# A change to a kernel

A Trainium2 kernel in raw Bass. Each change is traced through the code before it is run; then its result is given, and at the end why.

## The inputs

From the reference program:

~~~python
kernel_name = 'mk_xattn_ffn_d1_seqx_r8_d9a661'
~~~

The reference program's inputs, by name, type and shape:

~~~text
x: float32 [2, 512, 128]
ctx_1024: float32 [2, 32, 128]
L0_xattn_Wq: float32 [128, 128]
L0_xattn_Wk: float32 [128, 128]
L0_xattn_Wv: float32 [128, 128]
L0_xattn_Wo: float32 [128, 128]
L0_xattn_bo: float32 [128]
L0_ffn_centroids: float32 [8, 128]
L0_ffn_gamma: float32 [8, 128]
L0_ffn_beta: float32 [8, 128]
L0_ffn_W1: float32 [8, 512, 128]
L0_ffn_b1: float32 [8, 512]
L0_ffn_W2: float32 [8, 128, 512]
L0_ffn_b2: float32 [8, 128]
~~~

## The kernel

This version passes the check below. Parts that the changes do not touch are left out, as marked.

~~~python
from contextlib import ExitStack
import concourse.bass as bass
from concourse import mybir
F32 = mybir.dt.float32
BF16 = mybir.dt.bfloat16
I32 = mybir.dt.int32
ALU = mybir.AluOpType
ACT = mybir.ActivationFunctionType
X = mybir.AxisListType.X
P = 128
B, T, D = 2, 512, 128
TB = T // P
NT = B * TB
KV = 32
H, HD = 16, 8
HC = P // KV
C = H // HC
E, F = 8, 512
FC = F // P
EPS = 1e-5
SCALE = float(HD) ** -0.5
NEG = -1e37
NS = NT + E - 1
ROW = D + 3
LANES = 4
WARM = 5
VW = HC * HD + HC
YW = D + E
STOK = (0, 1, 5)
NOBODY = 4096
PA = dict(wk=0, ctx=128, wv=192, wq=320)
PA_W = 448
PB = dict(wo=0, wot=128, cen=256, gam=264, bet=272, b1=280, bo=312)
PB_W = 313
CF = dict(ident=0, gap=128, center=136, hmask=264, vmask=280, ones=312, desc=316, code=324, expert=332, slot=340, row=356)
CF_W = 357
CB = dict(ident=0, before=128, ones=256, spread=384, causal=896, lane=1024)
CB_W = 1152
def xattn_moe(nc, x, xt, pa, pb, cf, cb, b2, w1, w2, out):
    rows = nc.dram_tensor("token_rows", [B * T, ROW], F32, kind="Internal").ap()
# ... lines 41 to 44 left out
    with ctx:
        def sb(name, shape, dt=F32):
            return ctx.enter_context(nc.sbuf_tensor(name, shape, dt))
        def sem(name):
            return ctx.enter_context(nc.semaphore(name))
# ... lines 50 to 52 left out
        pbs = sb("pbs", [P, PB_W])
        cfs = sb("cfs", [P, CF_W])
        cbw = sb("cbw", [P, CB_W], mybir.dt.uint16)
        cbs = cbw[:, :].bitcast(BF16)
        b2s = sb("b2s", [1, E * D])
        w1s = sb("w1s", [P, E, F])
        w2s = sb("w2s", [P, E, FC * D])
        b2b = sb("b2b", [P, E, D])
        b1t = pbs[:, PB["b1"]:PB["b1"] + E * FC].rearrange("p (e c) -> p e c", e=E)
        ident = cfs[:, 0:P]
        identb = cbs[:, 0:P]
        identc = cfs[:, 0:YW]
# ... lines 65 to 77 left out
        xnt = sb("xnt", [P, NT * P])
# ... lines 79 to 82 left out
        rden = sb("rden", [P, B, TB * C, HC])
        o = sb("o", [P, B, T])
        ot = sb("ot", [P, B, T])
        st2 = sb("st2", [P, NT, 6])
        mv2 = sb("mv2", [P, NT, 2])
        u2 = sb("u2", [P, B, 2, TB])
        sd2 = sb("sd2", [P, B, 2, TB])
        r2 = sb("r2", [P, B, 2, TB])
# ... lines 91 to 94 left out
        oh = sb("oh", [P, NT + 1, E], BF16)
        pay = sb("pay", [P, NT, ROW])
        cnt = sb("cnt", [P, 2, E], I32)
        onesf = sb("onesf", [P, E])
        end = sb("end", [P, 2, E])
        mine = sb("mine", [P, NT, E])
        rank = sb("rank", [P, NT], I32)
        low = sb("low", [P, NT], I32)
        high = sb("high", [P, NT], I32)
        row_oh = sb("row_oh", [P, NT, P], BF16)
        base = sb("base", [P, NT, E])
        first_slot = sb("first_slot", [P, NT])
# ... lines 107 to 123 left out
        fin = sb("fin", [P, NS, D])
        ps = ctx.enter_context(nc.psum_tensor("ps", [P, 8, 512], F32))
        def sems(names):
            return [sem(n) for n in names.split()]
        s_x = [sem(f"s_x{b}") for b in range(B)]
        s_pa, s_pb, s_cf, s_cb, s_xt, s_b2, s_w1, s_w2 = sems("s_pa s_pb s_cf s_cb s_xt s_b2 s_w1 s_w2")
        s_blank, s_const, s_bcast, s_ctx4, s_kt, s_kblk, s_v4p, s_v4, s_vones = sems(
            "s_blank s_const s_bcast s_ctx4 s_kt s_kblk s_v4p s_v4 s_vones")
        s_cent, s_cents, s_woc, s_wocs, s_m, s_ms, s_xb = sems("s_cent s_cents s_woc s_wocs s_m s_ms s_xb")
        s_ve, s_sd, s_xn, s_xnt, s_xnts = sems("s_ve s_sd s_xn s_xnt s_xnts")
        s_stok, s_max, s_split, s_nmt, s_nmts = sems("s_stok s_max s_split s_nmt s_nmts")
        s_st, s_exp, s_pv, s_o, s_ot, s_ots, s_y = sems("s_st s_exp s_pv s_o s_ot s_ots s_y")
        s_oh, s_u2, s_sd2, s_nmr, s_paya, s_z, s_rank, s_row_oh, s_tile_oh, s_ids, s_idx, s_etab, s_written = sems(
            "s_oh s_u2 s_sd2 s_nmr s_paya s_z s_rank s_row_oh s_tile_oh s_ids s_idx s_etab s_written")
        s_zl = [sem(f"s_zl{j}") for j in range(LANES)]
        s_zt, s_zts, s_w1c, s_h, s_hs, s_hts, s_f, s_fb, s_fin, s_t2, s_out = sems(
            "s_zt s_zts s_w1c s_h s_hs s_hts s_f s_fb s_fin s_t2 s_out")
        s_dve = sem("s_dve")
        CREDIT = 2
        block = ctx.enter_context(nc.Block())
        @block.sync
        def _(sp):
            sp.dma_start(xs[:, 0:TB, :], x_tiles[0]).then_inc(s_x[0], 16)
            sp.dma_start(cfs[:, :], cf).then_inc(s_cf, 16)
            sp.dma_start(xs[:, TB:, :], x_tiles[1]).then_inc(s_x[1], 16)
            sp.dma_start(pbs[:, :], pb).then_inc(s_pb, 16)
            sp.dma_start(xts[:, :], xt).then_inc(s_xt, 16)
            sp.dma_start(cbw[:, :], cb).then_inc(s_cb, 16)
            sp.dma_start(b2s[:, :], b2).then_inc(s_b2, 16)
            sp.dma_start(w1s[:, :, :], w1).then_inc(s_w1, 16)
            sp.dma_start(w2s[:, :, :], w2).then_inc(s_w2, 16)
            for b in range(B):
                sp.wait_ge(s_paya, b + 1)
                sp.wait_ge(s_z, b + 1)
                sp.dma_start(row_tiles[b], pay[:, b * TB:(b + 1) * TB, :]).then_inc(s_written, 16)
        @block.gpsimd
        def _(pool):
            nc.gpsimd.memset(tiny[:, :], 1.0).then_inc(s_const, 1)
            nc.gpsimd.memset(oh[:, NT, :], 0.0)
            nc.gpsimd.memset(onesf[:, :], 1.0).then_inc(s_const, 1)
            pool.wait_ge(s_pa, 16)
            for b in range(B):
                c0 = PA["ctx"] + b * KV
                last = nc.gpsimd.tensor_copy(ctx4[:, b, :, :],
                                             pas[:, c0:c0 + KV].unsqueeze(1).to_broadcast([P, HC, KV]))
            last.then_inc(s_ctx4, 1)
            pool.wait_ge(s_cf, 16)
            nc.gpsimd.tensor_copy(v4[:, :, :, HC * HD:].rearrange("p b c h -> p (b c) h"),
                                  cfs[:, CF["ones"]:CF["ones"] + HC].unsqueeze(1).to_broadcast([P, B * C, HC])
                                  ).then_inc(s_vones, 1)
            nc.gpsimd.memset(zl[:, :, :], 0.0).then_inc(s_blank, 1)
            pool.wait_ge(s_b2, 16)
            nc.gpsimd.partition_broadcast(b2b[:, :, :].rearrange("p e d -> p (e d)"), b2s[0:1, :],
                                          channels=P).then_inc(s_bcast, 1)
            pool.wait_ge(s_blank, 1)
            pool.wait_ge(s_idx, 1)
            pool.wait_ge(s_written, 16 * B)
            def gather(n):
                if n >= LANES:
                    pool.wait_ge(s_zl[n % LANES], 16 * (n // LANES))
                    pool.wait_ge(s_zt, n - LANES + 1)
                    pool.wait_ge(s_t2, n - LANES + 1)
                nc.gpsimd.indirect_dma_start(
                    out=zl[:, n % LANES, :], out_offset=None,
                    in_=rows, in_offset=bass.IndirectOffsetOnAxis(ap=idx[:, n:n + 1], axis=0),
                    bounds_check=B * T - 1, oob_is_err=False).then_inc(s_zl[n % LANES], 16)
            def send(n):
                pool.wait_ge(s_fin, n + 1)
                nc.gpsimd.indirect_dma_start(
                    out=out_rows, out_offset=bass.IndirectOffsetOnAxis(ap=idx[:, n:n + 1], axis=0),
                    in_=fin[:, n, :], in_offset=None, bounds_check=B * T - 1, oob_is_err=False).then_inc(s_out, 16)
            for n in range(NS + 6):
                if n < NS:
                    gather(n)
                if n >= 6:
                    send(n - 6)
            pool.wait_ge(s_out, 16 * NS)
        @block.scalar
        def _(act):
            act.dma_start(pas[:, :], pa).then_inc(s_pa, 16)
            act.wait_ge(s_const, 1)
            nc.scalar.activation(tiny[:, 1:2], tiny[:, 0:1], ACT.Sqrt)
            def std(b):
                act.wait_ge(s_ve, b + 1)
                t = slice(b * TB, (b + 1) * TB)
                nc.scalar.activation(sd[:, t], ve[:, t], ACT.Sqrt).then_inc(s_sd, 1)
            std(0)
            act.wait_ge(s_cent, 1)
            nc.scalar.copy(cfs[:, CF["gap"]:CF["gap"] + E], ps[:, 0, 0:E]).then_inc(s_cents, 1)
            act.wait_ge(s_m, 1)
            nc.scalar.copy(ms[:, 0, :], ps[:, 6, :]).then_inc(s_ms, 1)
            act.wait_ge(s_xnt, 1)
            nc.scalar.copy(xnt[:, 0:T], ps[:, 2, :]).then_inc(s_xnts, 1)
            act.wait_ge(s_woc, 1)
            nc.scalar.copy(pbs[:, PB["cen"]:PB["cen"] + E], ps[:, 1, 0:E]).then_inc(s_wocs, 1)
            std(1)
            act.wait_ge(s_m, 2)
            nc.scalar.copy(ms[:, 1, :], ps[:, 7, :]).then_inc(s_ms, 1)
            act.wait_ge(s_xnt, 2)
            nc.scalar.copy(xnt[:, T:], ps[:, 3, :]).then_inc(s_xnts, 1)
            act.wait_ge(s_xt, 16)
            act.wait_ge(s_pb, 16)
            nc.scalar.activation(xts[:, :], xts[:, :], ACT.Identity, bias=pbs[:, PB["bo"]:PB["bo"] + 1]
                                 ).then_inc(s_xb, 1)
            nc.scalar.activation(tiny[:, 2:3], tiny[:, 0:1], ACT.Exp)
            for b in range(B):
                for c in range(C):
                    act.wait_ge(s_st, b * C + c + 1)
                    nc.scalar.activation(pt[:, b, c, :], ps[:, 2 + c % 2, :], ACT.Exp, scale=SCALE).then_inc(s_exp, 1)
            nc.scalar.activation(tiny[:, 1:2], tiny[:, 0:1], ACT.Sqrt)
            for b in range(B):
                act.wait_ge(s_ot, b + 1)
                nc.scalar.copy(ot[:, b, :], ps[:, b, :]).then_inc(s_ots, 1)
                act.wait_ge(s_u2, b + 1)
                nc.scalar.activation(sd2[:, b, :, :], u2[:, b, :, :], ACT.Sqrt).then_inc(s_sd2, 1)
                yb = 6 if b == 0 else 2
                act.wait_ge(s_nmr, b + 1)
                for k in range(TB):
                    last = nc.scalar.activation(pay[:, b * TB + k, 0:D],
                                                ps[:, yb + k // 2, (k % 2) * 256:(k % 2) * 256 + D], ACT.Identity,
                                                scale=r2[:, b, 1, k:k + 1], bias=nmr[:, b, k:k + 1])
                last.then_inc(s_z, 1)
            nc.scalar.activation(tiny[:, 3:4], tiny[:, 0:1], ACT.Sigmoid)
            act.wait_ge(s_etab, 1)
            act.wait_ge(s_w1, 16)
            def stage(n, par, lane, seen, e, later=True):
                if later:
                    act.wait_ge(s_h, n - 1)
                nc.scalar.copy(w1c[:, par, :], w1s[:, bass.ds(e, 1), :].rearrange("p a n -> p (a n)")
                               ).then_inc(s_w1c, 1)
                act.wait_ge(s_zl[lane], seen * 16 + 16)
                zrow = zl[:, lane, :]
                nc.scalar.activation(alpha[:, bass.ds(n, 1)], zrow[:, D + 2:D + 3], ACT.Sigmoid)
                nc.scalar.activation(t2[:, bass.ds(n, 1), :].rearrange("p a n -> p (a n)"), zrow[:, 0:D], ACT.Identity,
                                     scale=zrow[:, D:D + 1], bias=zrow[:, D + 1:D + 2]).then_inc(s_t2, 1)
            def relu(n, par):
                act.wait_ge(s_hs, n + 1 + CREDIT)
                act.wait_ge(s_f, n + 1)
                nc.scalar.activation(hts[:, par, :], hs[:, par, :], ACT.Relu).then_inc(s_hts, 1)
            regs = [act.alloc_register(name=f"act_end{k}") for k in range(3)]
            act.load(regs[0:2], etab[0:1, 0:2])
            act.load(regs[2:3], etab[0:1, NS - 1:NS])
            e_end = [act.snap(r, min_val=0, max_val=E - 1) for r in regs]
            for n in range(2):
                stage(n, n, n, 0, e_end[n], later=False)
            regs = [act.alloc_register(name=f"act_expert{k}") for k in range(4)]
            with act.Fori(0, 3) as i:
                act.load(regs, etab[0:1, bass.ds(i * 4 + 2, 4)])
                ee = [act.snap(r, min_val=0, max_val=E - 1) for r in regs]
                for j in range(4):
                    stage(i * 4 + 2 + j, j % 2, (2 + j) % LANES, i + (2 + j) // LANES, ee[j])
# ... lines 275 to 279 left out
        def _(dve):
            chain = [0]
            def ranks(b):
                return ps[:, 0 if b == 0 else 5, 0:TB * E].rearrange("p (t e) -> p t e", e=E)
            def link(ins):
                chain[0] += 1
                ins.then_inc(s_dve, 1)
                dve.wait_ge(s_dve, chain[0])
            def link_both(one, two):
                one.then_inc(s_dve, 1)
                two.then_inc(s_dve, 1)
                chain[0] += 2
                dve.wait_ge(s_dve, chain[0])
            def stats(b):
                dve.wait_ge(s_x[b], 16)
                for t in range(b * TB, (b + 1) * TB):
                    last = nc.vector.bn_stats(st[:, t, :], xs[:, t, :])
                link(last)
                for t in range(b * TB, (b + 1) * TB):
                    last = nc.vector.bn_aggr(mv[:, t, :], st[:, t, :])
                link(last)
                t = slice(b * TB, (b + 1) * TB)
                nc.vector.tensor_scalar(ve[:, t], mv[:, t, 1], EPS, None, ALU.add).then_inc(s_ve, 1)
            def normalise(b):
                dve.wait_ge(s_sd, b + 1)
                link(nc.vector.reciprocal(rs[:, b * TB:(b + 1) * TB], sd[:, b * TB:(b + 1) * TB]))
                for t in range(b * TB, (b + 1) * TB):
                    last = nc.vector.tensor_scalar(xn[:, t, :], xs[:, t, :], mv[:, t, 0:1], rs[:, t:t + 1],
                                                   ALU.subtract, ALU.mult)
                last.then_inc(s_xn, 1)
            def spread_keys(b):
                nc.vector.tensor_tensor(
                    kblk[:, b, :, :], ps[:, 4, b * KV:(b + 1) * KV].unsqueeze(1).to_broadcast([P, H, KV]),
                    cfs[:, CF["hmask"]:CF["hmask"] + H].unsqueeze(2).to_broadcast([P, H, KV]),
                    ALU.mult).then_inc(s_kblk, 1)
            stats(0)
            dve.wait_ge(s_cf, 16)
# ... lines 317 to 322 left out
            for b in range(B):
                nc.vector.tensor_tensor(
                    v4[:, b, :, 0:HC * HD], ps[:, 5, b * P:(b + 1) * P].rearrange("p (c n) -> p c n", c=C),
                    cfs[:, CF["vmask"]:CF["vmask"] + HC * HD].unsqueeze(1).to_broadcast([P, C, HC * HD]),
                    ALU.mult).then_inc(s_v4, 1)
            normalise(1)
            def head_max(b, k):
                n = b * TB + k
                dve.wait_ge(s_stok, n + 1)
                nc.vector.tensor_reduce(nm[:, b, k, :], ps[:, STOK[n % 3], :].rearrange("p (h k) -> p h k", h=H),
                                        X, ALU.max, negate=True).then_inc(s_max, 1)
            def split(b):
                dve.wait_ge(s_max, (b + 1) * TB)
                link(nc.vector.tensor_copy(nm2[:, b, :, 0, :], nm[:, b, :, :]))
                nc.vector.tensor_tensor(nm2[:, b, :, 1, :], nm[:, b, :, :], nm2[:, b, :, 0, :],
                                        ALU.subtract).then_inc(s_split, 1)
            def shift_rows(b):
                dve.wait_ge(s_nmt, b + 1)
                nc.vector.tensor_copy(nmt[:, b, :], ps[0:2 * H, 4, b * (T // 2):(b + 1) * (T // 2)].bitcast(BF16)
                                      ).then_inc(s_nmts, 1)
            for k in range(TB):
                head_max(0, k)
            split(0)
            head_max(1, 0)
            head_max(1, 1)
            shift_rows(0)
            head_max(1, 2)
            head_max(1, 3)
            split(1)
            shift_rows(1)
            for b in range(B):
                dve.wait_ge(s_pv, b + 1)
                pv = ps[:, 4:6, :].rearrange("p a (u n) -> p (a u) n", n=64)
                link(nc.vector.reciprocal(rden[:, b, :, :], pv[:, :, HC * HD:VW]))
                nc.vector.tensor_tensor(
                    o[:, b, :].rearrange("p (u h d) -> p u h d", h=HC, d=HD),
                    pv[:, :, 0:HC * HD].rearrange("p u (h d) -> p u h d", h=HC),
                    rden[:, b, :, :].unsqueeze(3).to_broadcast([P, TB * C, HC, HD]), ALU.mult).then_inc(s_o, 1)
                t = slice(b * TB, (b + 1) * TB)
                yb = 6 if b == 0 else 2
                ys = ps[:, yb:yb + 2, :].rearrange("p a (t n) -> p (a t) n", t=2)
                dve.wait_ge(s_y, b + 1)
                sc = ys[:, :, D:YW]
                descb = desc.unsqueeze(1).to_broadcast([P, TB, E])
                def stats2(k):
                    return nc.vector.bn_stats(st2[:, b * TB + k, :], ys[:, k, 0:D])
                link_both(nc.vector.tensor_reduce(mx[:, t], sc, X, ALU.max), stats2(0))
                link_both(nc.vector.tensor_tensor(top[:, 0, b, :, :], sc,
                                                  mx[:, t].unsqueeze(2).to_broadcast([P, TB, E]), ALU.is_equal),
                          stats2(1))
                link_both(nc.vector.tensor_tensor(top[:, 1, b, :, :], top[:, 0, b, :, :], descb, ALU.mult), stats2(2))
                link_both(nc.vector.tensor_reduce(mx2[:, t], top[:, 1, b, :, :], X, ALU.max), stats2(3))
                nc.vector.tensor_tensor(oh[:, t, :], descb, mx2[:, t].unsqueeze(2).to_broadcast([P, TB, E]),
                                        ALU.is_equal).then_inc(s_oh, 1)
                for k in range(TB):
                    last = nc.vector.bn_aggr(mv2[:, b * TB + k, :], st2[:, b * TB + k, :])
                link(last)
                nc.vector.tensor_scalar(u2[:, b, 0, :], mv2[:, t, 1], EPS, None, ALU.add)
                nc.vector.tensor_scalar(u2[:, b, 1, :], mv2[:, t, 1], 1.0 + EPS, EPS * EPS, ALU.mult,
                                        ALU.add).then_inc(s_u2, 1)
                def norm2():
                    dve.wait_ge(s_sd2, b + 1)
                    link(nc.vector.reciprocal(r2[:, b, :, :], sd2[:, b, :, :]))
                    nc.vector.scalar_tensor_tensor(nmr[:, b, :], mv2[:, t, 0], -1.0, r2[:, b, 1, :], ALU.mult,
                                                   ALU.mult).then_inc(s_nmr, 1)
                def payload():
                    nc.vector.scalar_tensor_tensor(pay[:, t, D], r2[:, b, 0, :], 1.0, sd2[:, b, 1, :], ALU.add,
                                                   ALU.mult)
                    nc.vector.tensor_copy(pay[:, t, D + 1], mv2[:, t, 0])
                    nc.vector.tensor_tensor(pay[:, t, D + 2], r2[:, b, 0, :], mx[:, t], ALU.mult).then_inc(s_paya, 1)
                def own_rank():
                    return nc.vector.tensor_tensor(mine[:, t, :], ranks(b), oh[:, t, :], ALU.mult)
                def whole_rank():
                    with nc.allow_low_precision("whole numbers below 2^11"):
                        return nc.vector.tensor_reduce(rank[:, t], mine[:, t, :], X, ALU.add)
                def row_of():
                    return nc.vector.tensor_scalar(low[:, t], rank[:, t], P - 1, None, ALU.bitwise_and)
                def row_onehot():
                    nc.vector.tensor_tensor(row_oh[:, t, :],
                                            cbs[:, CB["lane"]:CB["lane"] + P].unsqueeze(1).to_broadcast([P, TB, P]),
                                            low[:, t].unsqueeze(2).to_broadcast([P, TB, P]),
                                            ALU.is_equal).then_inc(s_row_oh, 1)
                if b == 0:
                    norm2()
                    payload()
                    dve.wait_ge(s_rank, 1)
                    link(own_rank())
                    link(whole_rank())
                    link(row_of())
                    row_onehot()
            dve.wait_ge(s_rank, 2)
            dve.wait_ge(s_const, 2)
            counts = ps[:, 5, TB * E:(TB + 1) * E]
            link_both(nc.vector.tensor_scalar(cnt[:, 0, :], counts, float(P - 1), None, ALU.add), own_rank())
            link_both(nc.vector.tensor_scalar(cnt[:, 1, :], cnt[:, 0, :], -P, None, ALU.bitwise_and), whole_rank())
            link_both(nc.vector.tensor_tensor_scan(end[:, 0, :], onesf[:, :], cnt[:, 1, :], 0.0, ALU.mult, ALU.add),
                      row_of())
            norm2()
            link_both(nc.vector.tensor_tensor(end[:, 1, :], end[:, 0, :], cnt[:, 1, :], ALU.subtract),
                      nc.vector.tensor_scalar(high[:, :], rank[:, :], -P, None, ALU.bitwise_and))
            row_onehot()
            link(nc.vector.tensor_tensor(base[:, :, :], oh[:, 0:NT, :],
                                         end[:, 1, :].unsqueeze(1).to_broadcast([P, NT, E]), ALU.mult))
            link(nc.vector.tensor_reduce(first_slot[:, :], base[:, :, :], X, ALU.add))
            link(nc.vector.tensor_tensor(tile[:, :], first_slot[:, :], high[:, :], ALU.add))
            link(nc.vector.tensor_tensor(tile_oh[:, :, :], tile[:, :].unsqueeze(2).to_broadcast([P, NT, NS]),
                                         cfs[:, CF["slot"]:CF["slot"] + NS].unsqueeze(1).to_broadcast([P, NT, NS]),
                                         ALU.is_equal))
            nc.vector.tensor_scalar(tile_code[:, 0, :, :], tile_oh[:, :, :], cfs[:, CF["row"]:CF["row"] + 1], None,
                                    ALU.mult)
            nc.vector.tensor_tensor(tile_code[:, 1, :, :], tile_oh[:, :, :],
                                    cfs[:, CF["code"]:CF["code"] + NT].unsqueeze(2).to_broadcast([P, NT, NS]),
                                    ALU.mult).then_inc(s_tile_oh, 1)
            payload()
            S1 = NS + 1
            link(nc.vector.tensor_tensor(ge[:, 0, :, :],
                                         cfs[:, CF["slot"]:CF["slot"] + S1].unsqueeze(2).to_broadcast([P, S1, E]),
                                         end[:, 0, :].unsqueeze(1).to_broadcast([P, S1, E]), ALU.is_ge))
            link(nc.vector.tensor_reduce(es[:, 0, :], ge[:, 0, :, :], X, ALU.add))
            link(nc.vector.tensor_scalar(es[:, 1, :], es[:, 0, :], float(E - 1), None, ALU.min))
            nc.vector.tensor_copy(etab[:, :], es[:, 1, :]).then_inc(s_etab, 1)
            dve.wait_ge(s_ids, 1)
            nc.vector.tensor_scalar(idx[:, :], ps[:, 4, 0:NS], float(NOBODY), None, ALU.add).then_inc(s_idx, 1)
            link(nc.vector.tensor_tensor(ge[:, 1, :, :], es[:, 1, :].unsqueeze(2).to_broadcast([P, S1, E]),
                                         cfs[:, CF["expert"]:CF["expert"] + E].unsqueeze(1).to_broadcast([P, S1, E]),
                                         ALU.is_equal))
            for k, name in ((2, "gam"), (3, "bet")):
                link(nc.vector.tensor_tensor(ge[:, k, :, :], ge[:, 1, :, :],
                                             pbs[:, PB[name]:PB[name] + E].unsqueeze(1).to_broadcast([P, S1, E]),
                                             ALU.mult))
                link(nc.vector.tensor_reduce((gsel if k == 2 else bsel)[:, :], ge[:, k, :, :], X, ALU.add))
            dve.wait_ge(s_bcast, 1)
            nc.vector.engine_nop().then_inc(s_zts, CREDIT)
            nc.vector.engine_nop().then_inc(s_hs, CREDIT)
            nc.vector.engine_nop().then_inc(s_fb, CREDIT)
            def scale_shift(n, par):
                dve.wait_ge(s_zt, n + 1)
                nc.vector.tensor_scalar(zts[:, par, :], ps[:, 6 + par, 0:P], gsel[:, bass.ds(n, 1)],
                                        bsel[:, bass.ds(n, 1)], ALU.mult, ALU.add).then_inc(s_zts, 1)
            def add_bias(n, par, e, later=True):
                dve.wait_ge(s_h, n + 1)
                if later:
                    dve.wait_ge(s_hts, n - 1)
                nc.vector.tensor_tensor(hs[:, par, :].rearrange("p (c n) -> p c n", c=FC),
                                        ps[:, par, :].rearrange("p (c n) -> p c n", c=FC),
                                        b1t[:, bass.ds(e, 1), :].rearrange("p a c -> p (a c)").unsqueeze(2)
                                        .to_broadcast([P, FC, P]), ALU.add).then_inc(s_hs, 1)
            def finish(n, par, e):
                dve.wait_ge(s_f, n + 1 + CREDIT)
                nc.vector.tensor_tensor(fb[:, par, :], ps[:, 4 + par, 0:D],
                                        b2b[:, bass.ds(e, 1), :].rearrange("p a n -> p (a n)"),
                                        ALU.add).then_inc(s_fb, 1)
                dve.wait_ge(s_t2, n + 1)
                dve.wait_ge(s_fb, n + 1 + CREDIT)
                nc.vector.scalar_tensor_tensor(fin[:, bass.ds(n, 1), :].rearrange("p a n -> p (a n)"), fb[:, par, :],
                                               alpha[:, bass.ds(n, 1)],
                                               t2[:, bass.ds(n, 1), :].rearrange("p a n -> p (a n)"),
                                               ALU.mult, ALU.add).then_inc(s_fin, 1)
            regs = [dve.alloc_register(name=f"dve_end{k}") for k in range(2 + NS - 12)]
            dve.load(regs[0:2], etab[0:1, 0:2])
# ... lines 483 to 501 left out
        def _(pe):
            mm = nc.tensor.matmul
            pe.wait_ge(s_pa, 16)
            mm(ps[:, 4, 0:B * KV], pas[:, 0:P], pas[:, PA["ctx"]:PA["ctx"] + B * KV],
               start=True, stop=True).then_inc(s_kt, 1)
            pe.wait_ge(s_cf, 16)
            pe.wait_ge(s_pb, 16)
            mm(ps[:, 0, 0:E], cfs[:, CF["center"]:CF["center"] + P], pbs[:, PB["cen"]:PB["cen"] + E],
               start=True, stop=True).then_inc(s_cent, 1)
            def fold_keys(b):
                pe.wait_ge(s_kblk, b + 1)
                mm(ps[:, 6 + b, :], pas[:, PA["wq"]:PA["wq"] + P], kblk[:, b, :, :].rearrange("p h k -> p (h k)"),
                   start=True, stop=True).then_inc(s_m, 1)
            def turn_x(b):
                pe.wait_ge(s_xn, b + 1)
                for k in range(TB):
                    last = nc.tensor.transpose(ps[:, 2 + b, k * P:(k + 1) * P], xn[:, b * TB + k, :], ident)
                last.then_inc(s_xnt, 1)
# ... lines 520 to 522 left out
            mm(ps[:, 1, 0:E], pbs[:, PB["wo"]:PB["wo"] + P], cfs[:, CF["gap"]:CF["gap"] + E],
               start=True, stop=True).then_inc(s_woc, 1)
            fold_keys(1)
            pe.wait_ge(s_ctx4, 1)
# ... lines 527 to 548 left out
            def shift_cols(b):
                pe.wait_ge(s_split, b + 1)
                for k in range(TB):
                    c0 = b * (T // 2) + k * 64
                    last = nc.tensor.transpose(ps[0:2 * H, 4, c0:c0 + 64].bitcast(BF16),
                                               nm2[:, b, k, :, :].rearrange("p a h -> p (a h)"), identb)
                last.then_inc(s_nmt, 1)
            def scores_t(b, c):
                n = b * C + c
                if n >= 2:
                    pe.wait_ge(s_exp, n - 1)
                pe.wait_ge(s_nmts, b + 1)
                bank = ps[:, 2 + c % 2, :]
                mm(bank, ms[:, b, c * P:(c + 1) * P], xnt[:, b * T:(b + 1) * T], start=True, stop=False)
                mm(bank[:, 0:KV], causal, identb[0:KV, 0:KV], start=False, stop=False)
                mm(bank, cbs[0:2 * H, CB["spread"] + c * P:CB["spread"] + (c + 1) * P], nmt[:, b, :],
                   start=False, stop=True).then_inc(s_st, 1)
            def weigh(b, c):
                pe.wait_ge(s_exp, b * C + c + 1)
                for k in range(TB):
                    u = k * C + c
                    last = mm(ps[:, 4 + u // 8, (u % 8) * 64:(u % 8) * 64 + VW], pt[:, b, c, k * P:(k + 1) * P],
                              v4[:, b, c, :], start=True, stop=True)
                if c == C - 1:
                    last.then_inc(s_pv, 1)
            def y_of(b, k):
                return ps[:, (6 if b == 0 else 2) + k // 2, (k % 2) * 256:(k % 2) * 256 + YW]
            def residual(b):
                for k in range(TB):
                    mm(y_of(b, k), xts[:, (b * TB + k) * P:(b * TB + k + 1) * P], identc, start=k % 2 == 0,
                       stop=False, skip_group_check=True)
            def turn_o(b):
                pe.wait_ge(s_o, b + 1)
                for k in range(TB):
                    last = nc.tensor.transpose(ps[:, b, k * P:(k + 1) * P], o[:, b, k * P:(k + 1) * P], ident)
                last.then_inc(s_ot, 1)
            def project(b):
                pe.wait_ge(s_ots, b + 1)
                for k in range(TB):
                    last = mm(y_of(b, k), ot[:, b, k * P:(k + 1) * P], wo_ext, start=False, stop=True,
                              skip_group_check=True)
                last.then_inc(s_y, 1)
            before = cbs[:, CB["before"]:CB["before"] + P]
            ones = cbs[:, CB["ones"]:CB["ones"] + P]
            def rank_batch_0():
                pe.wait_ge(s_oh, 1)
                out0 = ps[:, 0, 0:TB * E].rearrange("p (t e) -> p t e", e=E)
                last = mm(out0, before, oh[:, 0:TB, :], start=True, stop=False)
                for t in range(TB - 1):
                    last = mm(out0[:, t + 1:, :], ones, oh[:, t:t + 1, :].to_broadcast([P, TB - 1 - t, E]),
                              start=False, stop=t == TB - 2)
                last.then_inc(s_rank, 1)
            ranks1 = ps[:, 5, 0:(TB + 1) * E].rearrange("p (t e) -> p t e", e=E)
            def seed_ranks():
                pe.wait_ge(s_const, 2)
                for t in range(TB):
                    ins = mm(ranks1, ones, oh[:, t:t + 1, :].to_broadcast([P, TB + 1, E]), start=t == 0, stop=False)
                    if t == 0:
                        ins.then_inc(s_f, CREDIT)
# ... lines 608 to 623 left out
            pe.wait_ge(s_nmts, B)
            for c in range(C):
                scores_t(1, c)
                weigh(0, c)
            turn_o(0)
            weigh(1, 0)
            weigh(1, 1)
            project(0)
            weigh(1, 2)
            weigh(1, 3)
            residual(1)
            rank_batch_0()
            turn_o(1)
            seed_ranks()
            project(1)
            pe.wait_ge(s_oh, B)
            mm(ranks1, before, oh[:, TB:, :], start=False, stop=False)
            for t in range(TB, NT):
                last = mm(ranks1[:, t + 1 - TB:, :], ones, oh[:, t:t + 1, :].to_broadcast([P, NT - t, E]),
                          start=False, stop=t == NT - 1)
            last.then_inc(s_rank, 1)
            pe.wait_ge(s_row_oh, B)
            pe.wait_ge(s_tile_oh, 1)
            for t in range(NT):
                for part in range(2):
                    last = mm(ps[:, 4, 0:NS], row_oh[:, t, :], tile_code[:, part, t, :],
                              start=t + part == 0, stop=t == NT - 1 and part == 1)
            last.then_inc(s_ids, 1)
            for k in range(WARM):
                mm(ps[:, 1, :], cfs[:, 0:P], xnt[:, 0:T], start=True, stop=True)
            def turn(n, par, lane, seen):
                pe.wait_ge(s_zl[lane], seen * 16 + 16)
                pe.wait_ge(s_zts, n + 1)
                nc.tensor.transpose(ps[:, 6 + par, 0:P], zl[:, lane, 0:D], ident).then_inc(s_zt, 1)
            def first(n, par):
                pe.wait_ge(s_w1c, n + 1)
                pe.wait_ge(s_zts, n + 1 + CREDIT)
                pe.wait_ge(s_hs, n + 1)
                for c in range(FC):
                    last = mm(ps[:, par, c * P:(c + 1) * P], w1c[:, par, c * P:(c + 1) * P], zts[:, par, :],
                              start=True, stop=True)
                last.then_inc(s_h, 1)
            def second(n, par, e):
                pe.wait_ge(s_hts, n + 1)
                pe.wait_ge(s_fb, n + 1)
                for c in range(FC):
                    last = mm(ps[:, 4 + par, 0:D], hts[:, par, c * P:(c + 1) * P],
                              w2s[:, bass.ds(e, 1), c * D:(c + 1) * D].rearrange("p a n -> p (a n)"),
                              start=c == 0, stop=c == FC - 1)
                last.then_inc(s_f, 1)
            pe.wait_ge(s_etab, 1)
            pe.wait_ge(s_w2, 16)
            regs = [pe.alloc_register(name=f"pe_end{k}") for k in range(NS - 12)]
# ... lines 677 to 683 left out
            regs = [pe.alloc_register(name=f"pe_expert{k}") for k in range(4)]
            with pe.Fori(0, 3) as i:
                pe.load(regs, etab[0:1, bass.ds(i * 4, 4)])
                ee = [pe.snap(r, min_val=0, max_val=E - 1) for r in regs]
# ... lines 688 to 718 left out
def kernel(x, ctx_1024, L0_xattn_Wq, L0_xattn_Wk, L0_xattn_Wv, L0_xattn_Wo, L0_xattn_bo, L0_ffn_centroids,
# ... lines 720 to 724 left out
    def a(v):
        return np.asarray(v)
# ... lines 727 to 742 left out
    aps = [nc.dram_tensor(f"in_{k}", v.shape, mb.dt.from_np(v.dtype), kind="ExternalInput").ap()
           for k, v in arrays.items()]
    out = nc.dram_tensor("out", (B, T, D), mb.dt.float32, kind="ExternalOutput").ap()
# ... lines 746 to 749 left out
~~~

## The check

Each version is built for the chip and then run in the instruction-level simulator with its race detector on. The run must end, and the outputs must be finite and agree with the reference within bounds. A version can fail by a data race, a semaphore race, a deadlock, NaN or inf, wrong values, a read of memory that it has not written, or a refusal by the build. The simulator fills memory that was never written with NaN and refuses most reads of bytes that still belong to an earlier tile. The race detector takes semaphore waits and drains, with what follows from them, as order. Queue order serves between TensorE's matmuls and transposes, except in the row-tile case below; on another engine it does not order a compute instruction's write after an earlier compute instruction's read, whatever the distance. It also counts as data races, when nothing orders them, two engines on one PSUM bank and 32-partition quadrant, reads included; two matmuls from different row tiles of one tiling mode into one bank and quadrant; and two Pool instructions in which different Q7 cores both read or both write the same 16 partitions, the cores being counted from each operand's start partition. A wait on an engine's compute instruction covers its earlier compute instructions. Most reads of SBUF or PSUM bytes last written under another tensor's name are refused, padding included.

## Change 1, to the kernel above

~~~diff
--- before.py
+++ after.py
@@ -23,8 +23,9 @@
 NS = NT + E - 1
 ROW = D + 3
 LANES = 4
-WARM = 5
+WARM = 6, 8, 16
 VW = HC * HD + HC
+OT = (0, 1), (1, 6)
 YW = D + E
 STOK = (0, 1, 5)
 NOBODY = 4096
@@ -133,8 +134,8 @@
         s_ve, s_sd, s_xn, s_xnt, s_xnts = sems("s_ve s_sd s_xn s_xnt s_xnts")
         s_stok, s_max, s_split, s_nmt, s_nmts = sems("s_stok s_max s_split s_nmt s_nmts")
         s_st, s_exp, s_pv, s_o, s_ot, s_ots, s_y = sems("s_st s_exp s_pv s_o s_ot s_ots s_y")
-        s_oh, s_u2, s_sd2, s_nmr, s_paya, s_z, s_rank, s_row_oh, s_tile_oh, s_ids, s_idx, s_etab, s_written = sems(
-            "s_oh s_u2 s_sd2 s_nmr s_paya s_z s_rank s_row_oh s_tile_oh s_ids s_idx s_etab s_written")
+        s_oh, s_u2, s_sd2, s_nmr, s_paya, s_za, s_zd, s_rank, s_row_oh, s_tile_oh, s_ids, s_idx, s_etab, s_written = sems(
+            "s_oh s_u2 s_sd2 s_nmr s_paya s_za s_zd s_rank s_row_oh s_tile_oh s_ids s_idx s_etab s_written")
         s_zl = [sem(f"s_zl{j}") for j in range(LANES)]
         s_zt, s_zts, s_w1c, s_h, s_hs, s_hts, s_f, s_fb, s_fin, s_t2, s_out = sems(
             "s_zt s_zts s_w1c s_h s_hs s_hts s_f s_fb s_fin s_t2 s_out")
@@ -154,7 +155,8 @@
             sp.dma_start(w2s[:, :, :], w2).then_inc(s_w2, 16)
             for b in range(B):
                 sp.wait_ge(s_paya, b + 1)
-                sp.wait_ge(s_z, b + 1)
+                sp.wait_ge(s_za, b + 1)
+                sp.wait_ge(s_zd, b + 1)
                 sp.dma_start(row_tiles[b], pay[:, b * TB:(b + 1) * TB, :]).then_inc(s_written, 16)
         @block.gpsimd
         def _(pool):
@@ -232,17 +234,19 @@
                     nc.scalar.activation(pt[:, b, c, :], ps[:, 2 + c % 2, :], ACT.Exp, scale=SCALE).then_inc(s_exp, 1)
             nc.scalar.activation(tiny[:, 1:2], tiny[:, 0:1], ACT.Sqrt)
             for b in range(B):
-                act.wait_ge(s_ot, b + 1)
-                nc.scalar.copy(ot[:, b, :], ps[:, b, :]).then_inc(s_ots, 1)
+                for a in range(2):
+                    act.wait_ge(s_ot, b * 2 + a + 1)
+                    h = slice(a * T // 2, (a + 1) * T // 2)
+                    nc.scalar.copy(ot[:, b, h], ps[:, OT[b][a], 0:T // 2]).then_inc(s_ots, 1)
                 act.wait_ge(s_u2, b + 1)
                 nc.scalar.activation(sd2[:, b, :, :], u2[:, b, :, :], ACT.Sqrt).then_inc(s_sd2, 1)
                 yb = 6 if b == 0 else 2
                 act.wait_ge(s_nmr, b + 1)
-                for k in range(TB):
+                for k in range(TB - 1):
                     last = nc.scalar.activation(pay[:, b * TB + k, 0:D],
                                                 ps[:, yb + k // 2, (k % 2) * 256:(k % 2) * 256 + D], ACT.Identity,
                                                 scale=r2[:, b, 1, k:k + 1], bias=nmr[:, b, k:k + 1])
-                last.then_inc(s_z, 1)
+                last.then_inc(s_za, 1)
             nc.scalar.activation(tiny[:, 3:4], tiny[:, 0:1], ACT.Sigmoid)
             act.wait_ge(s_etab, 1)
             act.wait_ge(s_w1, 16)
@@ -350,14 +354,40 @@
             head_max(1, 3)
             split(1)
             shift_rows(1)
+            def tiles(b):
+                return slice(b * TB, (b + 1) * TB)
+            def own_rank(b):
+                dve.wait_ge(s_rank, b + 1)
+                return nc.vector.tensor_tensor(mine[:, tiles(b), :], ranks(b), oh[:, tiles(b), :], ALU.mult)
+            def whole_rank(b):
+                with nc.allow_low_precision("whole numbers below 2^11"):
+                    return nc.vector.tensor_reduce(rank[:, tiles(b)], mine[:, tiles(b), :], X, ALU.add)
+            def row_of(b):
+                return nc.vector.tensor_scalar(low[:, tiles(b)], rank[:, tiles(b)], P - 1, None, ALU.bitwise_and)
+            def row_onehot(b):
+                nc.vector.tensor_tensor(row_oh[:, tiles(b), :],
+                                        cbs[:, CB["lane"]:CB["lane"] + P].unsqueeze(1).to_broadcast([P, TB, P]),
+                                        low[:, tiles(b)].unsqueeze(2).to_broadcast([P, TB, P]),
+                                        ALU.is_equal).then_inc(s_row_oh, 1)
+            def normalise_o(b):
+                dve.wait_ge(s_pv, b + 1)
+                half = TB * C // 2
+                pv = [ps[:, 4 + a, :].rearrange("p (u n) -> p u n", n=64) for a in range(2)]
+                link_both(*[nc.vector.reciprocal(rden[:, b, a * half:(a + 1) * half, :], pv[a][:, :, HC * HD:VW])
+                            for a in range(2)])
+                for a in range(2):
+                    nc.vector.tensor_tensor(
+                        o[:, b, a * T // 2:(a + 1) * T // 2].rearrange("p (u h d) -> p u h d", h=HC, d=HD),
+                        pv[a][:, :, 0:HC * HD].rearrange("p u (h d) -> p u h d", h=HC),
+                        rden[:, b, a * half:(a + 1) * half, :].unsqueeze(3).to_broadcast([P, half, HC, HD]),
+                        ALU.mult).then_inc(s_o, 1)
             for b in range(B):
-                dve.wait_ge(s_pv, b + 1)
-                pv = ps[:, 4:6, :].rearrange("p a (u n) -> p (a u) n", n=64)
-                link(nc.vector.reciprocal(rden[:, b, :, :], pv[:, :, HC * HD:VW]))
-                nc.vector.tensor_tensor(
-                    o[:, b, :].rearrange("p (u h d) -> p u h d", h=HC, d=HD),
-                    pv[:, :, 0:HC * HD].rearrange("p u (h d) -> p u h d", h=HC),
-                    rden[:, b, :, :].unsqueeze(3).to_broadcast([P, TB * C, HC, HD]), ALU.mult).then_inc(s_o, 1)
+                normalise_o(b)
+                if b == 1:
+                    link(own_rank(0))
+                    link(whole_rank(0))
+                    link(row_of(0))
+                    row_onehot(0)
                 t = slice(b * TB, (b + 1) * TB)
                 yb = 6 if b == 0 else 2
                 ys = ps[:, yb:yb + 2, :].rearrange("p a (t n) -> p (a t) n", t=2)
@@ -386,41 +416,28 @@
                     nc.vector.scalar_tensor_tensor(nmr[:, b, :], mv2[:, t, 0], -1.0, r2[:, b, 1, :], ALU.mult,
                                                    ALU.mult).then_inc(s_nmr, 1)
                 def payload():
+                    nc.vector.tensor_scalar(pay[:, b * TB + TB - 1, 0:D], ys[:, TB - 1, 0:D],
+                                            mv2[:, b * TB + TB - 1, 0:1], r2[:, b, 1, TB - 1:TB],
+                                            ALU.subtract, ALU.mult).then_inc(s_zd, 1)
                     nc.vector.scalar_tensor_tensor(pay[:, t, D], r2[:, b, 0, :], 1.0, sd2[:, b, 1, :], ALU.add,
                                                    ALU.mult)
                     nc.vector.tensor_copy(pay[:, t, D + 1], mv2[:, t, 0])
                     nc.vector.tensor_tensor(pay[:, t, D + 2], r2[:, b, 0, :], mx[:, t], ALU.mult).then_inc(s_paya, 1)
-                def own_rank():
-                    return nc.vector.tensor_tensor(mine[:, t, :], ranks(b), oh[:, t, :], ALU.mult)
-                def whole_rank():
-                    with nc.allow_low_precision("whole numbers below 2^11"):
-                        return nc.vector.tensor_reduce(rank[:, t], mine[:, t, :], X, ALU.add)
-                def row_of():
-                    return nc.vector.tensor_scalar(low[:, t], rank[:, t], P - 1, None, ALU.bitwise_and)
-                def row_onehot():
-                    nc.vector.tensor_tensor(row_oh[:, t, :],
-                                            cbs[:, CB["lane"]:CB["lane"] + P].unsqueeze(1).to_broadcast([P, TB, P]),
-                                            low[:, t].unsqueeze(2).to_broadcast([P, TB, P]),
-                                            ALU.is_equal).then_inc(s_row_oh, 1)
                 if b == 0:
                     norm2()
                     payload()
-                    dve.wait_ge(s_rank, 1)
-                    link(own_rank())
-                    link(whole_rank())
-                    link(row_of())
-                    row_onehot()
             dve.wait_ge(s_rank, 2)
             dve.wait_ge(s_const, 2)
             counts = ps[:, 5, TB * E:(TB + 1) * E]
-            link_both(nc.vector.tensor_scalar(cnt[:, 0, :], counts, float(P - 1), None, ALU.add), own_rank())
-            link_both(nc.vector.tensor_scalar(cnt[:, 1, :], cnt[:, 0, :], -P, None, ALU.bitwise_and), whole_rank())
+            link_both(nc.vector.tensor_scalar(cnt[:, 0, :], counts, float(P - 1), None, ALU.add), own_rank(1))
+            link_both(nc.vector.tensor_scalar(cnt[:, 1, :], cnt[:, 0, :], -P, None, ALU.bitwise_and), whole_rank(1))
             link_both(nc.vector.tensor_tensor_scan(end[:, 0, :], onesf[:, :], cnt[:, 1, :], 0.0, ALU.mult, ALU.add),
-                      row_of())
+                      row_of(1))
             norm2()
+            payload()
             link_both(nc.vector.tensor_tensor(end[:, 1, :], end[:, 0, :], cnt[:, 1, :], ALU.subtract),
                       nc.vector.tensor_scalar(high[:, :], rank[:, :], -P, None, ALU.bitwise_and))
-            row_onehot()
+            row_onehot(1)
             link(nc.vector.tensor_tensor(base[:, :, :], oh[:, 0:NT, :],
                                          end[:, 1, :].unsqueeze(1).to_broadcast([P, NT, E]), ALU.mult))
             link(nc.vector.tensor_reduce(first_slot[:, :], base[:, :, :], X, ALU.add))
@@ -433,7 +450,6 @@
             nc.vector.tensor_tensor(tile_code[:, 1, :, :], tile_oh[:, :, :],
                                     cfs[:, CF["code"]:CF["code"] + NT].unsqueeze(2).to_broadcast([P, NT, NS]),
                                     ALU.mult).then_inc(s_tile_oh, 1)
-            payload()
             S1 = NS + 1
             link(nc.vector.tensor_tensor(ge[:, 0, :, :],
                                          cfs[:, CF["slot"]:CF["slot"] + S1].unsqueeze(2).to_broadcast([P, S1, E]),
@@ -578,16 +594,25 @@
                     mm(y_of(b, k), xts[:, (b * TB + k) * P:(b * TB + k + 1) * P], identc, start=k % 2 == 0,
                        stop=False, skip_group_check=True)
             def turn_o(b):
-                pe.wait_ge(s_o, b + 1)
+                if b == 1:
+                    pe.wait_ge(s_za, 1)
+                    pe.wait_ge(s_zd, 1)
                 for k in range(TB):
-                    last = nc.tensor.transpose(ps[:, b, k * P:(k + 1) * P], o[:, b, k * P:(k + 1) * P], ident)
-                last.then_inc(s_ot, 1)
+                    if k % 2 == 0:
+                        pe.wait_ge(s_o, b * 2 + k // 2 + 1)
+                    last = nc.tensor.transpose(ps[:, OT[b][k // 2], k % 2 * P:(k % 2 + 1) * P], o[:, b, k * P:(k + 1) * P], ident)
+                    if k % 2 == 1:
+                        last.then_inc(s_ot, 1)
             def project(b):
-                pe.wait_ge(s_ots, b + 1)
                 for k in range(TB):
+                    if k % 2 == 0:
+                        pe.wait_ge(s_ots, b * 2 + k // 2 + 1)
                     last = mm(y_of(b, k), ot[:, b, k * P:(k + 1) * P], wo_ext, start=False, stop=True,
                               skip_group_check=True)
                 last.then_inc(s_y, 1)
+            def keep_clock_up(bank, times):
+                for k in range(times):
+                    mm(ps[:, bank, :], cbs[:, 0:P], cbs[:, 0:512], start=True, stop=True)
             before = cbs[:, CB["before"]:CB["before"] + P]
             ones = cbs[:, CB["ones"]:CB["ones"] + P]
             def rank_batch_0():
@@ -633,6 +658,7 @@
             weigh(1, 3)
             residual(1)
             rank_batch_0()
+            keep_clock_up(1, WARM[0])
             turn_o(1)
             seed_ranks()
             project(1)
@@ -642,6 +668,7 @@
                 last = mm(ranks1[:, t + 1 - TB:, :], ones, oh[:, t:t + 1, :].to_broadcast([P, NT - t, E]),
                           start=False, stop=t == NT - 1)
             last.then_inc(s_rank, 1)
+            keep_clock_up(1, WARM[1])
             pe.wait_ge(s_row_oh, B)
             pe.wait_ge(s_tile_oh, 1)
             for t in range(NT):
@@ -649,8 +676,7 @@
                     last = mm(ps[:, 4, 0:NS], row_oh[:, t, :], tile_code[:, part, t, :],
                               start=t + part == 0, stop=t == NT - 1 and part == 1)
             last.then_inc(s_ids, 1)
-            for k in range(WARM):
-                mm(ps[:, 1, :], cfs[:, 0:P], xnt[:, 0:T], start=True, stop=True)
+            keep_clock_up(1, WARM[2])
             def turn(n, par, lane, seen):
                 pe.wait_ge(s_zl[lane], seen * 16 + 16)
                 pe.wait_ge(s_zts, n + 1)
~~~

### Trace

1. Diff in order.
- Constants: `WARM` becomes (6, 8, 16); new `OT = (0, 1), (1, 6)`.
- Semaphores: `s_z` splits into `s_za` (ScalarE) and `s_zd` (VectorE).
- SP: the row store waits on both, plus `s_paya`.
- ScalarE: the `ot` copy becomes two halves from banks `OT[b][a]`, columns 0:256; payload activations run k = 0, 1, 2 only.
- VectorE: rank helpers hoisted with an explicit b; `normalise_o` works per bank (4, 5) and increments `s_o` twice per batch; the batch 0 ranks move after `normalise_o(1)`; `payload()` gains a `tensor_scalar` on the k = 3 tile; the batch 1 payload moves earlier.
- PE: `turn_o` and `project` per half; `turn_o(1)` waits on `s_za` and `s_zd`; `keep_clock_up` writes bank 1 with 6, 8 and 16 matmuls.

2. Constants and shapes of `normalise_o`. HC = 4, C = 4, VW = 36, half = 8. `ps[:, 4 + a, :]` as (u n) with n = 64 gives u = 8. `weigh` puts u = k*4 + c in bank 4 + u//8, so bank 4 holds k = 0, 1 and bank 5 holds k = 2, 3. The slice of `o` is 256 wide = 8*4*8. `link_both` adds 2 to `s_dve` and waits for both, so `rden` is complete before either multiply. Closed.

3. Does `weigh(1, 0)` overwrite banks 4 and 5 under a VectorE read? `turn_o(0)` waits `s_o` at 1 for k = 0 and at 2 for k = 2. The second increment sits on the bank 5 multiply, and a wait covers the earlier instructions. `weigh(1, 0)` follows on PE. Closed by `pe.wait_ge(s_o, b * 2 + k // 2 + 1)`.

4. Banks 0 and 1 in `turn_o(0)`. `head_max` read banks 0, 1 and 5 on VectorE before the `s_o` increments, so they are covered. ScalarE waits `s_ot` 1, reads bank 0, then waits 2 and reads bank 1. PE may be writing bank 1 during the bank 0 read, which is a different bank. `project(0)` writes bank 6 while ScalarE may read bank 1. Its k = 2 wait is `s_ots` 2, so `rank_batch_0` (bank 0) and the first `keep_clock_up` (bank 1) come after both copies. Closed.

5. `keep_clock_up` operands: `cbs[:, 0:P]` and `cbs[:, 0:512]` are bf16, within 1152 columns, filled by the DMA to `cbw`. `causal` and `spread` come from the same view for scores issued earlier on PE; the line that waits on `s_cb` there is left out. 512 fp32 columns fill exactly one bank. Legal.

6. `turn_o(1)`: k = 0, 1 go to bank 1 and k = 2, 3 to bank 6. Bank 6 held y of batch 0. Its readers are ScalarE k = 0, 1 (`s_za` 1 covers them) and VectorE statistics and scores, all before the `s_zd` increment. Both are waited at 1. ScalarE then reads bank 1 at `s_ot` 3 and bank 6 at `s_ot` 4, while `project(1)` writes banks 2 and 3. The 8 warm matmuls on bank 1 follow the `s_ots` 4 wait. Closed.

7. `seed_ranks` writes bank 5 after `turn_o(1)`, whose k = 2 wait is `s_o` 4, after the last pv read. Later `turn(0, ...)` writes bank 6 behind the `s_zts` wait, long after `s_ots` 4. Bank 0 keeps the batch 0 ranks until `first`; `own_rank(0)` is before the `s_row_oh` increments that PE waits for. Closed.

8. Deadlock? VectorE for b = 0 needs `s_y` 1, from `project(0)`, which needs `s_ots` 2, `s_ot` 2 and `s_o` 2: all available. Its `payload()` needs `s_sd2` 1 only. `normalise_o(1)` needs `s_pv` 2, issued before PE's `s_oh` wait. `own_rank(0)` needs `s_rank` 1, which needs `s_oh` 1, already given. `turn_o(1)` needs `s_za` 1 (after `s_nmr` 1) and `s_zd` 1, then `s_o` 3 and 4. No cycle in the printed lines.

9. The new `tensor_scalar`. It reads `ys[:, TB - 1, 0:D]`, that is k = 3. `ys` splits each bank into two tiles of 256 columns, so k = 3 lies in bank yb + 1, columns 256:384. The `[P, 1]` operands `mv2` and `r2` are fp32 and behind links, and `(y - mean) * r2` matches `scale`/`bias` of the activations. One PSUM tensor input, so the operands are legal and the values right.

10. Who else touches bank yb + 1 then? ScalarE's loop is `for k in range(TB - 1)`: k = 0 and 1 read bank yb, and k = 2 reads `yb + 2 // 2` = yb + 1, columns 0:128. For b = 0 both engines read bank 7; for b = 1 both read bank 3. All 128 partitions, so all four quadrants.

11. Is there an order between them? ScalarE starts after `act.wait_ge(s_nmr, b + 1)`. `s_nmr` is incremented by the last instruction of `norm2()`, and `payload()` comes directly after with the `tensor_scalar` first. That orders `norm2` before ScalarE's reads, not the `tensor_scalar`. The other direction needs VectorE to wait on `s_za`, but only SP and PE wait on it. Conversely ScalarE never waits on `s_zd`. Between `norm2()` and the read there is no VectorE wait at all. For b = 1 the sequence is again `norm2()` then `payload()`.

12. Could read against read be harmless? The Trainium skill's PSUM page says that a ScalarE read with a VectorE read of one bank and quadrant collides even at disjoint columns, raising `PSUM_COLLISION` and returning wrong data. The check counts such pairs as races, reads included. In the earlier form ScalarE alone read all four y tiles after `s_nmr`, and the VectorE reads of those banks came before it. The new read breaks that separation.

13. Other points. `s_zd` and `s_paya` are both met in order by SP; `pay` columns are all written: k = 0..2 by ScalarE, k = 3 by VectorE, the last three columns by VectorE. The moved batch 1 payload reads `mx`, `sd2` and `r2`, all finished. The left out PE lines could not supply an order for the ScalarE/VectorE pair, since both engines' code between `s_nmr` and the reads is printed.

14. Weighing: one fault found, the unordered ScalarE read of y tile k = 2 and VectorE read of y tile k = 3 in bank 7, repeated in bank 3. It is independent of the schedule for a detector that goes by semaphores, and is first met in batch 0. The expected result is a data race report on a PSUM bank.

Verdict before the run: it fails with a data race (chance of passing: 4 in 100).

### Result

The version failed with a data race.

~~~text
PsumBankConflict: PSUM bank conflict (core 0): Activation READ(ps) and the earlier DVE READ(ps) both use PSUM bank 7, partitions 0-31, and nothing orders them: the earlier instruction is DVE instruction #68 and engine Activation is only synchronized with DVE instructions through #67.
Prior Instruction I-581 : DVE TensorScalarPtr out=[dt.float32@pay_set+393:[[1048, 128], [1, 128]]] in=[dt.float32@ps_set+3840:[[4096, 128], [1, 128]], dt.float32@mv2_set+6:[[16, 128], [1, 1]], dt.float32@r2_set+7:[[16, 128], [1, 1]]] op0=AluOpType.subtract reverse0=False op1=AluOpType.mult reverse1=False apply_transpose=False is_tensor_scalar_addr=False is_scalar_tensor_tensor=False is_tensor_tensor_scan=False negate_second_output=False  update:S[s_zd]++1
Current Instruction I-275 : ACT Activation out=[dt.float32@pay_set+262:[[1048, 128], [1, 128]]] in=[dt.float32@ps_set+3584:[[4096, 128], [1, 128]], dt.float32@nmr_set+2:[[8, 128], [1, 1]], dt.float32@r2_set+6:[[16, 128], [1, 1]], 0] func=ActivationFunctionType.Identity  update:S[s_za]++1
~~~

## Trying a fix

Steps 10 and 11 found it: DVE #68, I-581, reads tile 3 of bank 7 and increments `s_zd`; Activation I-275 reads tile 2 knowing DVE only through #67, the `s_nmr` instruction. ScalarE must wait on `s_zd` before k = 2, for both batches; tiles 0 and 1 need no wait.

~~~diff
--- before.py
+++ after.py
@@ -244,4 +244,6 @@
                 act.wait_ge(s_nmr, b + 1)
                 for k in range(TB - 1):
+                    if k == 2:
+                        act.wait_ge(s_zd, b + 1)
                     last = nc.scalar.activation(pay[:, b * TB + k, 0:D],
                                                 ps[:, yb + k // 2, (k % 2) * 256:(k % 2) * 256 + D], ACT.Identity,
~~~

The wait puts ScalarE's tile 2 read after VectorE's tile 3 read in bank 7 and, one batch later, bank 3. VectorE reaches that read after `s_sd2`, which ScalarE has already incremented, so no cycle arises. The second `s_zd` increment follows the first on VectorE, so the count is safe. The remaining risk is a fault hidden behind this one, in the new bank 1 and bank 6 uses or in left-out lines. Chance of passing: 87 in 100.

The patched version passed the check.

The pass confirms that no second fault lay behind the first under this check; the patched version was not run on a chip. The patch cures both batches with the order that the shared bank needs. It gives up any overlap of the tile 2 and tile 3 reads, and makes the `s_zd` waits on SP and PE redundant beside `s_za`. A wait for `s_za` at `b + 1` before VectorE's read would also order the pair (not run).

## Why change 1 failed

The deciding rule is in the check's text and in the Trainium skill's PSUM page: two engines in one bank and quadrant collide, reads and disjoint columns included. That page measured mostly wrong data for overlapping readers, so on a chip the two reads can return wrong data when they overlap in time (not run here). Before the change, ScalarE alone read the y banks once `norm2()` had finished.

The trace in hindsight. The forecast before the run was right, with the cause the message gives. Step 10 found the shared bank and step 11 decided the case; both hold. The result settles the bank 7 doubt of steps 10 to 12. The repeat in bank 3 for batch 1 was not run to a report, but the same lines produce it, and the patched version's wait takes `b + 1` and so covers it too. Step 5 rests partly on a left-out line, the PE wait on `s_cb`. Step 6 errs in one clause: `project(1)` waits for `s_ots` 3 before it writes bank 2 and for `s_ots` 4 before it writes bank 3, so ScalarE's bank 1 read ends before either, and only the bank 2 writes can overlap its bank 6 read; the step's conclusion stands. The patched version keeps the `turn_o(1)` use of bank 6 and the `keep_clock_up` matmuls, and the check accepts them.

To carry over. When accesses to a PSUM region, reads or writes, are divided between two engines, such as ScalarE and VectorE, compute the bank of every tile on each side. Where no wait separates the engines, the division must fall on a bank boundary (or on separate 32-partition quadrants), because disjoint columns and read-only access do not help.
